# A change to a kernel

A Trainium2 kernel in raw Bass. Each change is traced through the code before it is run; then its result is given, and at the end why.

## The inputs

From the reference program:

~~~python
kernel_name = 'mk_macaron_d1_jaxref_r8_ea3c8a'
_drawn_inputs = setup_inputs
def setup_inputs(seed: int=0):
    np.random.seed(seed)
    _w = jnp.asarray
    def _L0_attn_setup():
        import jax, jax.numpy as jnp
        import numpy as np
        B, S, D_MODEL = (2, 256, 128)
        NUM_HEADS, ATTN_DIM = (16, 64)
        key = jax.random.key(seed)
        ks = jax.random.split(key, 9)
        scale = 1.0 / np.sqrt(D_MODEL)
        states = jax.random.normal(ks[0], (B, S, D_MODEL), dtype=jnp.float32)
        Wq = jax.random.normal(ks[1], (D_MODEL, NUM_HEADS * ATTN_DIM), dtype=jnp.float32) * scale
        bq = jnp.zeros((NUM_HEADS * ATTN_DIM,), dtype=jnp.float32)
        Wk = jax.random.normal(ks[2], (D_MODEL, NUM_HEADS * ATTN_DIM), dtype=jnp.float32) * scale
        bk = jnp.zeros((NUM_HEADS * ATTN_DIM,), dtype=jnp.float32)
        Wv = jax.random.normal(ks[3], (D_MODEL, NUM_HEADS * ATTN_DIM), dtype=jnp.float32) * scale
        bv = jnp.zeros((NUM_HEADS * ATTN_DIM,), dtype=jnp.float32)
        Wo = jax.random.normal(ks[4], (NUM_HEADS * ATTN_DIM, D_MODEL), dtype=jnp.float32) * scale
        bo = jnp.zeros((D_MODEL,), dtype=jnp.float32)
        return {'states': states, 'Wq': Wq, 'bq': bq, 'Wk': Wk, 'bk': bk, 'Wv': Wv, 'bv': bv, 'Wo': Wo, 'bo': bo}
    _L0_attn_in = _L0_attn_setup()
    def _L0_ffn_setup():
        import jax, jax.numpy as jnp
        import numpy as np
        B, S, D = (4, 256, 128)
        E = 8
        DFF = 512
        CAP_FACTOR = 1.25
        key = jax.random.key(seed)
        ks = jax.random.split(key, 4)
        std_gate = float(np.sqrt(0.1 / D))
        inputs = jax.random.normal(ks[0], (B, S, D), dtype=jnp.float32)
        gate_w = jax.random.normal(ks[1], (E, D), dtype=jnp.float32) * std_gate
        w1 = jax.random.normal(ks[2], (E, D, DFF), dtype=jnp.float32) * (1.0 / np.sqrt(D))
        b1 = jnp.zeros((E, DFF), dtype=jnp.float32)
        w2 = jax.random.normal(ks[3], (E, DFF, D), dtype=jnp.float32) * (1.0 / np.sqrt(DFF))
        b2 = jnp.zeros((E, D), dtype=jnp.float32)
        return {'inputs': inputs, 'gate_w': gate_w, 'w1': w1, 'b1': b1, 'w2': w2, 'b2': b2}
    _L0_ffn_in = _L0_ffn_setup()
    _d = {'L0_attn_states': _L0_attn_in['states'], 'L0_attn_Wq': _L0_attn_in['Wq'], 'L0_attn_bq': _L0_attn_in['bq'], 'L0_attn_Wk': _L0_attn_in['Wk'], 'L0_attn_bk': _L0_attn_in['bk'], 'L0_attn_Wv': _L0_attn_in['Wv'], 'L0_attn_bv': _L0_attn_in['bv'], 'L0_attn_Wo': _L0_attn_in['Wo'], 'L0_attn_bo': _L0_attn_in['bo'], 'L0_ffn_gate_w': _L0_ffn_in['gate_w'], 'L0_ffn_w1': _L0_ffn_in['w1'], 'L0_ffn_b1': _L0_ffn_in['b1'], 'L0_ffn_w2': _L0_ffn_in['w2'], 'L0_ffn_b2': _L0_ffn_in['b2']}
    _x0 = _d['L0_attn_states']
    _d['L0_attn_states'] = jax.random.normal(jax.random.fold_in(jax.random.key(seed), 1), (4, 512, 128), dtype=_x0.dtype)
    del _x0
    return _d
def setup_inputs(seed=0):
    import zlib
    import numpy as np
    out = dict(_drawn_inputs(seed))
    spreads = {'L0_attn_bq': (0.0, 0.685),
     'L0_attn_bk': (0.0, 0.8),
     'L0_attn_bv': (0.0, 0.1),
     'L0_attn_bo': (0.0, 0.1),
     'L0_ffn_b1': (0.0, 0.509),
     'L0_ffn_b2': (0.0, 0.385)}
    factors = {}
    for name, (base, spread) in spreads.items():
        noise = np.random.default_rng([zlib.crc32(name.encode()), seed]).standard_normal(out[name].shape)
        drawn = base * np.exp(spread * noise) if base else spread * noise
        out[name] = jnp.asarray(drawn.astype(out[name].dtype))
    for name, factor in factors.items():
        out[name] = (out[name] * factor).astype(out[name].dtype)
    return out
~~~

## The kernel

This version passes the check below. Parts that the changes do not touch are left out, as marked.

~~~python
from contextlib import ExitStack
import numpy as np
import concourse.bass as bass
from concourse import mybir
F32 = mybir.dt.float32
F16 = mybir.dt.float16
BF16 = mybir.dt.bfloat16
U32 = mybir.dt.uint32
# ... lines 9 to 22 stand in the diff
CAP = 320
SLOTS = E * CAP
DFF = 512
FT = DFF // P
NPAIR = 8
HD = 64
# ... lines 29 to 35 stand in the diff
POOL_LOWS = [(0, 0), (0, 1), (2, 0), (2, 1)]
V_LOWS = [(1, 0), (1, 1)]
X_STATS, X_APPLY, X_TURN = {0: 2, 1: 3}, {0: 1, 1: 2, 2: 3}, {1: 1, 2: 2, 3: 3}
B1_COL, BQ_COL, BK_COL, BO_COL, GW_COL, ROWS = 0, 32, 40, 48, 49, 57
class Steps:
    def __init__(self, eng, sem, base, total):
        self.eng, self.sem, self.base, self.total, self.k = eng, sem, base, total, 0
    def done(self, ins):
        self.k += 1
        ins.then_inc(self.sem, 1)
        self.eng.wait_ge(self.sem, self.base + self.k)
    def end(self):
        assert self.k == self.total, (self.k, self.total)
def macaron(nc, x_d, wq, bq, wk, bk, wv, bv, wo, bo, gate_w, w1, b1, w2, b2, out):
    ctx = ExitStack()
    with ctx:
        def sb(name, shape, dt):
            return ctx.enter_context(nc.sbuf_tensor(name, shape, dt))
# ... lines 54 to 57 left out
        disp = [nc.dram_tensor(f"disp{k}", [SLOTS + NTOK, ROW], F32, kind="Internal").ap() for k in range(2)]
        ytok = [nc.dram_tensor(f"ytok{k}", [NTOK + SLOTS, P], F32, kind="Internal").ap() for k in range(2)]
        x_v = x_d.rearrange("b s d -> (b s) d").rearrange("(t p) d -> p t d", p=P)
        out_v = out.rearrange("b s d -> (b s) d").rearrange("(t p) d -> p t d", p=P)
        y_v = [y[0:NTOK, :].rearrange("(t p) d -> p t d", p=P) for y in ytok]
        X = sb("X", [P, NT, P], F32)
        XN = sb("XN", [P, NT, ROW], F32)
# ... lines 65 to 69 left out
        Wf = sb("Wf", [P, 4096], F32)
# ... lines 71 to 74 left out
        b2bc = sb("b2bc", [P, E * P], F32)
        rows = sb("rows", [ROWS, P], F32)
        RT = sb("RT", [P, ROWS], F32)
        empty = sb("empty", [P, SLOTS // P, ROW], F32)
        identf = sb("identf", [P, P], F32)
        identb = sb("identb", [P, P], BF16)
        onesb = sb("onesb", [P, P], BF16)
        lower = sb("lower", [P, P], BF16)
        maskn = sb("maskn", [P, P], BF16)
        pick = sb("pick", [P, E], F32)
        ebase = sb("ebase", [P, E], F32)
        tok = sb("tok", [P, NT], F32)
        number = sb("number", [P, NT], U32)
# ... lines 88 to 93 stand in the diff
        r0 = sb("r0", [P, NT], F32)
        ra = sb("ra", [P, NT], F32)
        rb = sb("rb", [P, NT], F32)
# ... lines 97 to 110 left out
        base = sb("base", [P, NT], F32)
# ... lines 112 to 117 left out
        idx = sb("idx", [P, NT], U32)
        XE = [sb(f"XE{u}", [P, 3, ROW], F32) for u in range(2)]
        nxt = [sb(f"nxt{u}", [P, 3], U32) for u in range(2)]
        who = [sb(f"who{u}", [P, 3], U32) for u in range(2)]
# ... lines 122 to 126 left out
        am = sb("am", [P, 8], F32)
# ... lines 128 to 131 left out
        Pf = [[sb(f"Pf{h}", [P, 1280], F32) for h in range(2)], [Wf[:, 1280 * h:1280 * (h + 1)] for h in range(2)]]
        Tv = [sb("Tv", [P, GN], F32), Wf[:, 2560:2560 + GN]]
# ... lines 134 to 138 left out
        CT = sb("CT", [P, NPAIR, GN], F32)
        yT = sb("yT", [P, GN], F32)
# ... lines 141 to 151 stand in the diff
        S = {n: sem(n) for n in names}
        w1_in, w2_in = [S["w1_in0"], S["w1_in1"]], [S["w2_in0"], S["w2_in1"]]
        xe_in, y_sc = [S["xe_in0"], S["xe_in1"]], [S["y_sc0"], S["y_sc1"]]
        half = lambda h: slice(HD * h, HD * h + HD)
        gsem = [sem(f"gathered{g}") for g in range(NG)]
        x_in = [sem(f"x_in{k}") for k in range(NS)]
# ... lines 158 to 161 left out
        def score_bank(h, c):
            return sc[2 * h + (c == 1)]
        @block.sync
        def _(sp):
            def load_w1(e, u):
                sp.dma_start(W1[u][:], w1[bass.ds(e, 1), :, :].rearrange("a d f -> (a d) f")).then_inc(w1_in[u], 16)
            def load_w2(e, u):
                sp.dma_start(W2[u][:], w2[bass.ds(e, 1), :, :].rearrange("a (t p) d -> p (a t) d", p=P)).then_inc(w2_in[u], 16)
            def load_tokens(e, u, phase):
# ... lines 171 to 192 stand in the diff
                n0 = E * phase
                def first_layer(e, u):
                    sp.wait_ge(S["xe_ready"], n0 + e + 1)
                    load_tokens(e + 2, u, phase)
                    sp.wait_ge(S["h_ps"], FT * (n0 + e + 1))
                    load_w1(e + 2, u)
                def second_layer(e, u):
                    sp.wait_ge(S["y_ps"], n0 + e + 1)
                    load_w2(e + 2, u)
                first_layer(0, 0)
                with sp.Fori(0, E // 2 - 2) as ee:
# ... lines 204 to 210 left out
                for u in range(2):
                    sp.wait_ge(y_sc[u], 48 * (E // 2) * (phase + 1))
                for g in range(NG):
                    sp.dma_start(G[:, GT * g:GT * g + GT, :], y_v[phase][:, GT * g:GT * g + GT, :]).then_inc(gsem[g], 16)
            with sp.Fori(0, NG) as g:
                sp.wait_ge(S["combined"], NG + 1 + g)
                sp.dma_start(out_v[:, bass.ds(GT * g, GT), :], X[:, bass.ds(GT * g, GT), :]).then_inc(S["out_done"], 16)
# ... lines 218 to 246 stand in the diff
                pool.tensor_tensor(r0[:, a], ve[:, a], mhalf[:, a], ALU.pow).then_inc(S["rs_pow"], 1)
            def dispatch(n, phase, k0, tiles):
                pool.wait_ge(S["idx_ready"], n + 1)
                pool.sem_inc(S["passed"], 1)
                for t in range(k0, k0 + tiles):
                    pool.indirect_dma_start(disp[phase], bass.IndirectOffsetOnAxis(ap=idx[:, t:t + 1], axis=0),
                                            XN[:, t, :], None).then_inc(S["scattered"], 16)
            def experts(phase):
                with pool.Fori(0, E // 2) as ee:
                    for u in range(2):
                        pool.wait_ge(S["y_ready"], E * phase + 2 * ee + u + 1)
                        pool.sem_inc(S["passed"], 1)
                        for j in range(3):
# ... lines 260 to 276 stand in the diff
            def v_low(i, u):
                pool.wait_ge(S["v_hi"], i + 1)
# ... lines 279 to 291 left out
            def batch_inv_std(b):
                inv_std(NS + NG + b, 0, GT)
            def batch_dispatch(b):
                dispatch(NS + b, 1, 0, GT)
            inv_std(NS, 0, GT)
            inv_std(NS + 1, 0, GT)
            for r in range(NPAIR):
# ... lines 299 to 305 stand in the diff
                    batch_inv_std(0)
            with pool.Fori(2, NG) as b:
# ... lines 308 to 317 left out
        def _(act):
            act.sem_inc(S["yt"], 1)
            act.sem_inc(S["ct_ready"], 1)
            act.dma_start(rows[B1_COL:B1_COL + 32, :], b1.rearrange("e (t p) -> (e t) p", p=P)).then_inc(S["rows_in"], 16)
            act.dma_start(rows[BQ_COL:BQ_COL + 8, :], bq.rearrange("(r p) -> r p", p=P)).then_inc(S["rows_in"], 16)
# ... lines 323 to 334 stand in the diff
                        for ft in range(FT):
                            k = FT * (2 * ee + u) + ft
                            act.wait_ge(S["h_ps"], FT * E * phase + k + 1)
                            act.activation(hT[u][:, ft, :], hbank[ft][:, 0:CAP], ACT.Relu,
                                           bias=RT[:, bass.ds(B1_COL + k, 1)]).then_inc(S["h_ready"], 1)
            def copy_xt(n, g, ps):
                act.wait_ge(S["xt_ps"], n + 1)
                act.activation(xT[:, GN * g:GN * g + GN], ps[:], ACT.Copy).then_inc(S["xt_ready"], 1)
            def exp_logits(n, k0, tiles):
                act.wait_ge(S["dl_ready"], n + 1)
                act.activation(el[:, k0:k0 + tiles], dl[:, k0:k0 + tiles], ACT.Exp).then_inc(S["el_ready"], 1)
# ... lines 346 to 358 stand in the diff
                act.dma_start(bvf[32 * k:32 * k + 1, :], bv.rearrange("(a n) -> a n", a=1)).then_inc(S["bv_in"], 16)
            experts(0)
            split_x(0)
            unscale = am[:, 5:6]
            def tanh_qk(i, r):
# ... lines 364 to 367 left out
                act.activation(Tq[u][:], pj0[:], ACT.Tanh, bias=RT[:, BQ_COL + r:BQ_COL + r + 1], scale=unscale).then_inc(S["tq"], 1)
                act.wait_ge(S["k_ps"], i + 1)
                act.activation(Tk[u][:], pj1[:], ACT.Tanh, bias=RT[:, BK_COL + r:BK_COL + r + 1], scale=unscale).then_inc(S["tk"], 1)
            def tanh_v(i, u):
# ... lines 372 to 374 left out
                act.activation(Tv[u][:], pj0[:], ACT.Tanh, scale=unscale).then_inc(S["tv"], 1)
# ... lines 376 to 381 left out
            def exps(s, u, c):
                a, n, _ = CHUNKS[c]
                for h in range(2):
# ... lines 385 to 387 left out
                    act.activation(Pf[u][h][:, a:a + n], score_bank(h, c)[:, 0:n], ACT.Exp, scale=0.125,
                                   bias=pshift[:]).then_inc(S["exp_done"], 1)
            def copy_ct(t, r):
                act.wait_ge(S["ct_ps"], t + 1)
                act.activation(CT[:, r, :], tT[:], ACT.Copy).then_inc(S["ct_ready"], 1)
            def out_tanh(b, ps):
                act.wait_ge(S["wo_ps"], b + 1)
                act.activation(yT[:], ps[:], ACT.Tanh, bias=RT[:, BO_COL:BO_COL + 1]).then_inc(S["yt"], 1)
# ... lines 396 to 427 left out
        def _(pe):
            mm = nc.tensor.matmul
# ... lines 430 to 433 left out
            def logits(g, at, ps, done):
                for t in range(GT):
                    o = E * (GT * at + t)
                    last = mm(ps[:, o:o + E], xT[:, P * (GT * g + t):P * (GT * g + t) + P], RT[:, GW_COL:GW_COL + E],
                              start=True, stop=True)
                if done:
                    last.then_inc(S["logit_ps"], 1)
            def rank_tokens(n, k0, tiles, ps):
                pe.wait_ge(S["mask_ready"], n + 1)
                mm(ps[:, 0:tiles * E], lower[:], mask[:, k0:k0 + tiles, :].rearrange("p t e -> p (t e)"), start=True, stop=False)
                for t in range(tiles - 1):
                    mm(ps[:, E * (t + 1):tiles * E].rearrange("p (t e) -> p t e", e=E), onesb[:],
                       mask[:, k0 + t:k0 + t + 1, :].broadcast_to([P, tiles - 1 - t, E]), start=False, stop=t == tiles - 2)
                for t in range(tiles):
                    last = mm(ps[:, tiles * E:(tiles + 1) * E], onesb[:], mask[:, k0 + t, :], start=t == 0, stop=t == tiles - 1)
                last.then_inc(S["rank_ps"], 1)
            def experts(phase):
                def tokens(n, u, cnt):
                    pe.wait_ge(xe_in[u], 32 * (cnt + 1))
                    nc.tensor.transpose(tT[:, 0:P], XE[u][:, 0, 0:P], identf[:])
                    nc.tensor.transpose(tT[:, P:2 * P], XE[u][:, 1, 0:P], identf[:])
                    m = CAP - 2 * P
                    nc.tensor.transpose(tT[:, 2 * P:CAP], XE[u][0:m, 2, 0:P], identf[0:m, 0:m]).then_inc(S["xe_ps"], 1)
                def hidden(n, u, cnt, first=False):
                    pe.wait_ge(w1_in[u], 16 * (cnt + 1))
                    pe.wait_ge(S["xe_ready"], n + 1)
                    for ft in range(FT):
                        if not first:
                            pe.wait_ge(S["h_ready"], FT * (n - 1) + ft + 1)
                        mm(hbank[ft][:, 0:CAP], W1[u][:, P * ft:P * ft + P], xeT[:], start=True, stop=True).then_inc(S["h_ps"], 1)
                def outputs(n, u, cnt):
                    pe.wait_ge(w2_in[u], 16 * (cnt + 1))
                    ybank = (pj0, pj1)[u]
                    for j, m in enumerate((P, P, CAP - 2 * P)):
                        for ft in range(FT):
                            if j == 0:
                                pe.wait_ge(S["h_ready"], FT * n + ft + 1)
                            last = mm(ybank[0:m, P * j:P * j + P], hT[u][:, ft, P * j:P * j + m], W2[u][:, ft, :],
                                      start=ft == 0, stop=ft == FT - 1)
                    last.then_inc(S["y_ps"], 1)
                n0, c0 = E * phase, E // 2 * phase
# ... lines 475 to 482 left out
                        outputs(n, u, c0 + ee)
                hidden(n0 + E - 1, 1, c0 + E // 2 - 1)
# ... lines 485 to 515 stand in the diff
                if g:
                    pe.wait_ge(S["x_lo"], g)
                transpose_group(xa, tT, S["xa_ps"])
# ... lines 519 to 522 left out
            def qk(i, b, r):
# ... lines 524 to 528 left out
                for w, ps, done in ((0, pj0, "q_ps"), (1, pj1, "k_ps")):
                    if w and not first:
                        pe.wait_ge(S["tk"], i)
                    if w and r == 0 and not first:
                        pe.wait_ge(S["rank_read"], NS + b - 1)
                    for t, (wl, xl) in enumerate(TERMS):
                        last = mm(ps[:], wpart(w, wl, r), (XL if xl else XH)[:, bass.ds(GN * b, GN)],
                                  start=t == 0, stop=t == 2)
                    last.then_inc(S[done], 1)
            def v(i, b, r):
                pe.wait_ge(S["tq"], i + 1)
                for t in range(GT):
                    o = pj0[:, P * t:P * t + P]
                    for k, (wl, xl) in enumerate(TERMS):
                        mm(o, (XL if xl else XH)[:, bass.ds(GN * b + P * t, P)], wpart(2, wl, r), start=k == 0, stop=False)
                    last = mm(o, onesb[:], bvs[:, P * r:P * r + P], start=False, stop=True)
                last.then_inc(S["v_ps"], 1)
            def scores(s, u, c, bank_read=None):
# ... lines 547 to 557 left out
                for kt in kts:
                    o, w = KOFF[kt] - a, GN - P * kt
                    for h in range(2):
                        mm(score_bank(h, c)[:, o:o + w], Tk[u][half(h), P * kt:P * kt + P], Tq[u][half(h), P * kt:GN],
# ... lines 562 to 585 left out
            def context_t(t, u):
                pe.wait_ge(S["ctxn"], 2 * t + 2)
                tt_free(t)
                transpose_group(cn[u], tT, S["ct_ps"])
            def project_out(b, ps, first=0, end=NPAIR):
                tt_free(NPAIR * b + end)
                for r in range(first, end):
                    last = mm(ps[:], Wf[:, 3072 + P * r:3072 + P * r + P], CT[:, r, :], start=r == 0, stop=r == NPAIR - 1)
                if end == NPAIR:
                    last.then_inc(S["wo_ps"], 1)
            def turn_out(b):
                pe.wait_ge(S["yt"], b + 2)
                for t in range(GT):
                    last = nc.tensor.transpose(tT[:, P * t:P * t + P], yT[:, P * t:P * t + P], identf[:])
                last.then_inc(S["yt_ps"], 1)
            def turn_batch(b):
                pe.wait_ge(S["xn_ready"], NG + b + 1)
                transpose_group(XN, tT, S["xt_ps"])
            def route_logits(b, ps):
                pe.wait_ge(S["xt_ready"], NG + b + 1)
                logits(0, 0, ps, True)
            def rank_batch(b, ps):
                rank_tokens(NS + b, 0, GT, ps)
            def step(b, r, project=True, score=True, mix=True, turn=True, early=None, late=None, end=None,
# ... lines 610 to 630 left out
                if late:
                    pe.wait_ge(S["tk"], i + 1)
                    late()
                if mix:
                    context(i - 2, u, 1)
                if end:
                    pe.wait_ge(S["exp_done"], 6 * (i - 1) + 3)
# ... lines 638 to 643 stand in the diff
                     tt_read=(S["x_lo"], NG) if r == 3 else None)
            with pe.Fori(1, NG) as b:
                early = {3: lambda: project_out(b - 1, tT), 4: lambda: turn_out(b - 1), 6: lambda: turn_batch(b - 1)}
# ... lines 647 to 649 left out
                late = {7: lambda: rank_batch(b - 1, pj1)}
                end = {6: lambda: route_logits(b - 1, sc[1])}
                c1_read = {7: (S["dl_ready"], NS + b)}
                for r in range(NPAIR):
                    step(b, r, early=early.get(r), late=late.get(r), end=end.get(r),
                         c1_read=c1_read.get(r), tt_read=tt_read.get(r))
            step(NG, 0, project=False)
            pairs = NPAIR * NG
            pe.wait_ge(S["rank_read"], NS + NG - 1)
            project_out(NG - 1, pj1, 0, 6)
# ... lines 660 to 662 left out
            project_out(NG - 1, pj1, 6, 7)
            context_t(pairs - 1, 1)
            project_out(NG - 1, pj1, 7, 8)
# ... lines 666 to 668 left out
            route_logits(NG - 1, sc[1])
            rank_batch(NG - 1, sc[3])
            experts(1)
        @block.vector
        def _(dve):
            cnt = {"ln": 0}
            def ln_stats(n, first_tile, k0, tiles):
                s = Steps(dve, S["stat_step"], 2 * n, 2)
                dve.memset(spare[:], 0.0)
                for t in range(tiles):
                    last = dve.bn_stats(st[:, k0 + t, :], X[:, bass.ds(first_tile + t, 1), :].rearrange("p a d -> p (a d)"))
                s.done(last)
                dve.memset(spare[:], 0.0)
                for t in range(k0, k0 + tiles):
                    last = dve.bn_aggr(mv[:, t, :], st[:, t, :])
                s.done(last)
                a = slice(k0, k0 + tiles)
                dve.tensor_scalar(ve[:, a], mv[:, a, 1], EPS, None, ALU.add).then_inc(S["var_ready"], 1)
                s.end()
            def ln_scale(n, k0, tiles):
                s = Steps(dve, S["scale_step"], 3 * n, 3)
                dve.wait_ge(S["rs_pow"], n + 1)
                a = slice(k0, k0 + tiles)
# ... lines 692 to 694 left out
                s.end()
            def ln_apply(dst, first_tile, k0, tiles, done):
                for t in range(tiles):
                    xt = X[:, bass.ds(first_tile + t, 1), :].rearrange("p a d -> p (a d)")
# ... lines 699 to 705 stand in the diff
                dve.wait_ge(S["logit_ps"], n + 1)
                s.done(dve.tensor_reduce(mx[:, a], lg, X_AXIS, ALU.max))
                dve.tensor_tensor(dl[:, a], lg, wide(mx), ALU.subtract).then_inc(S["dl_ready"], 1)
                dve.wait_ge(S["dl_ready"], n + 1)
                s.done(dve.tensor_scalar(m0[:, a], dl[:, a], 0.0, None, ALU.is_equal))
# ... lines 711 to 717 stand in the diff
                dve.wait_ge(S["mask_ready"], n + 1)
                dve.tensor_tensor(bases[:, a], every(ebase), mask[:, a], ALU.mult)
                dve.wait_ge(S["rank_ps"], n + 1)
                s.done(dve.tensor_tensor(pos[:, a], ps[:, 0:tiles * E].rearrange("p (t e) -> p t e", e=E), every(carry), ALU.add))
                dve.tensor_reduce(base[:, a], bases[:, a], X_AXIS, ALU.add)
                dve.tensor_tensor(carry[:], carry[:], ps[:, tiles * E:(tiles + 1) * E], ALU.add).then_inc(S["rank_read"], 1)
                s.done(dve.tensor_tensor(ranks[:, a], pos[:, a], mask[:, a], ALU.mult))
                s.done(dve.tensor_reduce(rank[:, a], ranks[:, a], X_AXIS, ALU.add))
                dve.tensor_scalar(keep[:, a], rank[:, a], float(CAP), None, ALU.is_le)
                s.done(dve.tensor_tensor(slot[:, a], rank[:, a], base[:, a], ALU.add))
# ... lines 728 to 733 stand in the diff
                s.done(dve.scalar_tensor_tensor(wts[:, tiles_at], pr[:, a], 0.5, keep[:, a], ALU.mult, ALU.mult))
                s.end()
            def experts(phase):
                m = CAP - 2 * P
                def tokens(n, u, cnt):
                    dve.wait_ge(xe_in[u], 32 * (cnt + 1))
                    dve.tensor_copy(nxt[u][:, 0:2], XE[u][:, 0:2, P:ROW].rearrange("p j a -> p (j a)").bitcast(U32))
                    dve.tensor_copy(nxt[u][0:m, 2:3], XE[u][0:m, 2, P:ROW].bitcast(U32))
                    dve.wait_ge(S["xe_ps"], n + 1)
                    dve.tensor_copy(xeT[:], tT[:, 0:CAP]).then_inc(S["xe_ready"], 1)
                def keep_numbers(n, u, cnt):
# ... lines 745 to 748 left out
                    dve.tensor_copy(who[u][0:m, 2:3], nxt[u][0:m, 2:3]).then_inc(S["kept"], 1)
                def outputs(n, e, u):
                    yb = (pj0, pj1)[u]
                    dve.wait_ge(S["y_ps"], n + 1)
                    bias = b2bc[:, bass.ds(P * e, P)]
                    dve.tensor_tensor(Y[u][:, 0:2, :], yb[:, 0:2 * P].rearrange("p (j d) -> p j d", j=2),
                                      bias.unsqueeze(1).broadcast_to([P, 2, P]), ALU.add)
# ... lines 756 to 762 stand in the diff
                                             ALU.subtract).then_inc(S["w_split"], 1)
                n0, c0 = E * phase, E // 2 * phase
                tokens(n0, 0, c0)
                tokens(n0 + 1, 1, c0)
                def pair(ee, last):
                    for u in range(2):
                        e = 2 * ee + u
                        keep_numbers(n0 + e, u, c0 + ee)
                        if not last:
                            dve.wait_ge(S["kept"], n0 + e + 1)
                            tokens(n0 + e + 2, u, c0 + ee + 1)
                        if phase == 0:
# ... lines 775 to 780 left out
            def combine(phase, g):
                dve.wait_ge(gsem[g], 16 * (phase + 1))
                for t in range(GT * g, GT * g + GT):
                    last = dve.scalar_tensor_tensor(X[:, t, :], G[:, t, :], wts[:, t:t + 1], X[:, t, :], ALU.mult, ALU.add)
                last.then_inc(S["combined"], 1)
            dve.memset(carry[:], 0.0).then_inc(S["carry0"], 1)
            def first_stats(k):
                dve.wait_ge(x_in[k], 16)
                ln_stats(k, FIRST[k][0], *FIRST[k])
            def first_apply(k):
                t0, tiles = FIRST[k]
# ... lines 792 to 826 stand in the diff
            s.done(dve.tensor_scalar(am[:, 5:6], am[:, 3:4], 2.0 ** -14, None, ALU.mult))
            s.end()
            dve.wait_ge(S["b2_in"], 16)
            experts(0)
            dve.wait_ge(S["bv_in"], 48)
            dve.wait_ge(S["bvs_zero"], 1)
            s = Steps(dve, S["bv_ready"], 0, 8)
            s.done(dve.tensor_scalar(bvr, bvf[:], am[:, 4:5], None, ALU.mult))
# ... lines 835 to 841 left out
            s.end()
            def x_stats(g):
                combine(0, g)
                dve.wait_ge(S["combined"], g + 1)
                ln_stats(NS + g, GT * g, 0, GT)
            def x_apply(g):
                ln_scale(NS + g, 0, GT)
# ... lines 849 to 851 left out
            def x_low(g):
                dve.wait_ge(S["x_hi"], g + 1)
                dve.tensor_tensor(XL[:, GN * g:GN * g + GN], tT[:], XH[:, GN * g:GN * g + GN], ALU.subtract).then_inc(S["x_lo"], 1)
# ... lines 855 to 871 left out
            def normalise(c, u, h):
                heads = cx[:, 0:GT * (HD + 1)].rearrange("p (t d) -> p t d", d=HD + 1)
# ... lines 874 to 880 left out
            def step(b, r, score=True, mix=True, turn=True, between=None, late=None):
# ... lines 882 to 892 left out
                if late:
                    late()
# ... lines 895 to 897 left out
            def add_out(b):
                dve.wait_ge(S["yt_ps"], b + 1)
                xg = X[:, bass.ds(GT * b, GT), :]
                dve.tensor_tensor(xg, xg, tT[:].rearrange("p (t d) -> p t d", d=P), ALU.add).then_inc(S["x_added"], 1)
                dve.wait_ge(S["x_added"], b + 1)
            def norm_batch(n, g):
                ln_scale(NS + NG - 1 + n, 0, GT)
                dve.wait_ge(S["scattered"], 16 * (NT + GT * g))
                dve.tensor_copy(XN[:, 0:GT, P:ROW].rearrange("p t a -> p (t a)").bitcast(U32), number[:, bass.ds(GT * g, GT)])
# ... lines 907 to 914 left out
                if r in X_STATS:
                    x_stats(X_STATS[r])
# ... lines 917 to 931 stand in the diff
            normalise(NPAIR * NG - 2, 0, 1)
            normalise(NPAIR * NG - 1, 1, 0)
            normalise(NPAIR * NG - 1, 1, 1)
# ... lines 935 to 943 stand in the diff
_INS = ["L0_attn_states", "L0_attn_Wq", "L0_attn_bq", "L0_attn_Wk", "L0_attn_bk", "L0_attn_Wv", "L0_attn_bv",
        "L0_attn_Wo", "L0_attn_bo", "L0_ffn_gate_w", "L0_ffn_w1", "L0_ffn_b1", "L0_ffn_w2", "L0_ffn_b2"]
# ... lines 946 to 958 left out
~~~

## The check

Each version is built for the chip and then run in the instruction-level simulator with its race detector on. The run must end, and the outputs must be finite and agree with the reference within bounds. A version can fail by a data race, a semaphore race, a deadlock, NaN or inf, wrong values, a read of memory that it has not written, or a refusal by the build. The simulator fills memory that was never written with NaN and refuses most reads of bytes that still belong to an earlier tile.

## Change 1, to the kernel above

~~~diff
--- before.py
+++ after.py
@@ -9,14 +9,13 @@
 ALU = mybir.AluOpType
 ACT = mybir.ActivationFunctionType
 X_AXIS = mybir.AxisListType.X
-ABSMAX = bass.bass_isa.ReduceOp.max
 P = 128
 NTOK = 2048
 NT = 16
 GT = 4
 NG = NT // GT
 GN = GT * P
-FIRST = ((0, 4), (4, 4), (8, 8))
+FIRST = tuple((GT * g, GT) for g in range(NG))
 NS = len(FIRST)
 ROW = P + 1
 E = 8
@@ -29,7 +28,8 @@
 EPS = 1e-5
 NEG = -30000.0
 LN_PSHIFT = float(np.log(16.0))
-ROUTE_STEPS = 13
+CHOOSE_STEPS, PLACE_STEPS, WEIGHT_STEPS = 4, 6, 3
+WPART = 3072 // E
 KOFF = [0, 512, 1024, 896]
 CHUNKS = [(0, 512, [0]), (512, 512, [1, 3]), (1024, 256, [2])]
 ORDER = [(c, h) for c in range(3) for h in range(2)]
@@ -88,6 +88,8 @@
         mhalf = sb("mhalf", [P, NT], F32)
         pshift = sb("pshift", [P, 1], F32)
         spare = sb("spare", [P, 1], F32)
+        onesf = sb("onesf", [1, P], F32)
+        amr = sb("amr", [1, 1], F32)
         st = sb("st", [P, NT, 6], F32)
         mv = sb("mv", [P, NT, 2], F32)
         ve = sb("ve", [P, NT], F32)
@@ -141,11 +143,11 @@
         sc = [bank(f"sc{i}") for i in range(4)]
         pj0, pj1, cx, tT = bank("pj0"), bank("pj1"), bank("cx"), bank("tT")
         hbank = sc
-        names = """w_in rows_in b2_in bv_in slots_empty consts bvs_zero bv_zero pool_const rt_ps rt_ready
+        names = """w_in wo_in rows_in b2_in bv_in slots_empty ytok_zero consts bvs_zero bv_zero pool_const rt_ps rt_ready
             carry0 stat_step scale_step var_ready rs_pow xn_ready xa_ready xa_ps xt_ps xt_ready
-            logit_ps dl_ready el_ready mask_ready rank_ps rank_read route_step idx_ready scattered
+            logit_ps dl_ready el_ready mask_ready rank_ps rank_read choose_step place_step weight_step idx_ready scattered
             w1_in0 w1_in1 w2_in0 w2_in1 xe_in0 xe_in1 xe_ps xe_ready h_ps h_ready y_ps y_ready y_sc0 y_sc1
-            kept combined passed amax amax_all wscale bv_ready w_split w_ready
+            kept combined passed amax amax_t amax_row amax_all wscale bv_ready w_split w_ready
             q_ps k_ps v_ps tq tk tv v_hi v_lo
             s_ps exp_done p_hi p_lo_v p_lo_p ctx_ps rden_ready ctxn ct_ps ct_ready wo_ps yt yt_ps x_added
             x_hi x_lo out_done""".split()
@@ -171,22 +173,30 @@
                 d = disp[phase]
                 sp.dma_start(XE[u][:, 0:2, :], d[bass.ds(e * CAP, 2 * P), :].rearrange("(p j) d -> p j d", j=2)).then_inc(xe_in[u], 16)
                 sp.dma_start(XE[u][0:CAP - 2 * P, 2, :], d[bass.ds(e * CAP + 2 * P, CAP - 2 * P), :]).then_inc(xe_in[u], 16)
-            def fill(phase):
+            def fill_slots(phase):
                 sp.dma_start(disp[phase][0:SLOTS, :].rearrange("(p j) d -> p j d", p=P), empty[:]).then_inc(S["slots_empty"], 16)
-                sp.dma_start(ytok[phase][0:NTOK, :].rearrange("(p j) d -> p j d", p=P), empty[:, 0:NT, 0:P]).then_inc(S["slots_empty"], 16)
+            def fill_tokens(phase):
+                sp.dma_start(ytok[phase][0:NTOK, :].rearrange("(p j) d -> p j d", p=P), empty[:, 0:NT, 0:P]).then_inc(S["ytok_zero"], 16)
             for k, (t0, tiles) in enumerate(FIRST):
                 sp.dma_start(X[:, t0:t0 + tiles, :], x_v[:, t0:t0 + tiles, :]).then_inc(x_in[k], 16)
             for phase in range(2):
                 if phase:
                     sp.wait_ge(S["y_ps"], E)
+                    fill_slots(1)
+                    fill_tokens(1)
                 else:
-                    sp.wait_ge(S["consts"], 2)
-                    fill(0)
+                    sp.wait_ge(S["consts"], 1)
+                    fill_slots(0)
+                    for k, w in enumerate((wq, wk, wv)):
+                        sp.dma_start(Wf[:, 1024 * k:1024 * (k + 1)], w).then_inc(S["w_in"], 16)
                 for u in range(2):
                     load_w1(u, u)
                     load_w2(u, u)
-                if phase:
-                    fill(1)
+                if not phase:
+                    fill_tokens(0)
+                    sp.dma_start(b2bc[:], b2.rearrange("e d -> (e d)").partition_broadcast(P)).then_inc(S["b2_in"], 16)
+                    sp.dma_start(Wf[:, 3072:4096].rearrange("p (r d) -> p r d", d=P),
+                                 wo.rearrange("(r p) d -> p r d", p=P)).then_inc(S["wo_in"], 16)
                 sp.wait_ge(S["scattered"], 16 * NT * (phase + 1))
                 load_tokens(0, 0, phase)
                 load_tokens(1, 1, phase)
@@ -218,29 +228,25 @@
             sp.wait_ge(S["out_done"], 16 * NG)
         @block.gpsimd
         def _(pool):
-            pool.memset(mhalf[:], -0.5)
+            pool.memset(empty[:], 0.0).then_inc(S["pool_const"], 1)
             pool.memset(identf[:], 0.0).then_inc(S["pool_const"], 1)
-            pool.memset(identb[:], 0.0).then_inc(S["pool_const"], 1)
-            pool.memset(onesb[:], 1.0).then_inc(S["pool_const"], 1)
-            pool.memset(maskn[:], 0.0).then_inc(S["pool_const"], 1)
+            pool.wait_ge(S["pool_const"], 1)
+            pool.iota(empty[:, :, P:ROW].bitcast(U32), [[1, SLOTS // P], [1, 1]], base=NTOK,
+                      channel_multiplier=SLOTS // P).then_inc(S["consts"], 1)
+            pool.wait_ge(S["pool_const"], 2)
+            pool.affine_select(out=identf[:], in_=identf[:], compare_op=ALU.not_equal, fill=1.0, base=0,
+                               pattern=[[-1, P]], channel_multiplier=1).then_inc(S["consts"], 1)
+            pool.memset(mhalf[:], -0.5).then_inc(S["pool_const"], 1)
             pool.memset(lower[:], 1.0).then_inc(S["pool_const"], 1)
-            pool.wait_ge(S["pool_const"], 5)
-            for m in (identf, identb):
-                pool.affine_select(out=m[:], in_=m[:], compare_op=ALU.not_equal, fill=1.0, base=0,
-                                   pattern=[[-1, P]], channel_multiplier=1)
-            pool.affine_select(out=maskn[:], in_=maskn[:], compare_op=ALU.is_ge, fill=NEG, base=0,
-                               pattern=[[1, P]], channel_multiplier=-1)
+            pool.memset(onesb[:], 1.0)
+            pool.memset(onesf[:], 1.0)
+            pool.wait_ge(S["pool_const"], 4)
             pool.affine_select(out=lower[:], in_=lower[:], compare_op=ALU.is_ge, fill=0.0, base=0,
                                pattern=[[1, P]], channel_multiplier=-1)
             pool.iota(pick[:], [[-1, E]], base=E, channel_multiplier=0, allow_small_or_imprecise_dtypes=True)
             pool.iota(ebase[:], [[CAP, E]], base=-1, channel_multiplier=0, allow_small_or_imprecise_dtypes=True)
             pool.iota(tok[:], [[P, NT]], base=SLOTS, channel_multiplier=1, allow_small_or_imprecise_dtypes=True)
-            pool.iota(number[:], [[P, NT]], base=0, channel_multiplier=1)
-            pool.memset(pshift[:], LN_PSHIFT).then_inc(S["consts"], 1)
-            pool.memset(empty[:], 0.0).then_inc(S["pool_const"], 1)
-            pool.wait_ge(S["pool_const"], 6)
-            pool.iota(empty[:, :, P:ROW].bitcast(U32), [[1, SLOTS // P], [1, 1]], base=NTOK,
-                      channel_multiplier=SLOTS // P).then_inc(S["consts"], 1)
+            pool.iota(number[:], [[P, NT]], base=0, channel_multiplier=1).then_inc(S["consts"], 1)
             def inv_std(n, k0, tiles):
                 a = slice(k0, k0 + tiles)
                 pool.wait_ge(S["var_ready"], n + 1)
@@ -260,17 +266,26 @@
                             m = min(P, CAP - P * j)
                             pool.indirect_dma_start(ytok[phase], bass.IndirectOffsetOnAxis(ap=who[u][0:m, j:j + 1], axis=0),
                                                     Y[u][0:m, j, :], None).then_inc(y_sc[u], 16)
-            for k, (t0, tiles) in enumerate(FIRST):
-                inv_std(k, t0, tiles)
+            inv_std(0, *FIRST[0])
+            inv_std(1, *FIRST[1])
             pool.memset(bvf[:], 0.0).then_inc(S["bv_zero"], 1)
+            inv_std(2, *FIRST[2])
             pool.memset(bvs[:], 0.0).then_inc(S["bvs_zero"], 1)
+            inv_std(3, *FIRST[3])
+            pool.memset(identb[:], 0.0).then_inc(S["pool_const"], 1)
+            pool.memset(maskn[:], 0.0).then_inc(S["pool_const"], 1)
+            pool.memset(pshift[:], LN_PSHIFT)
             for u in range(2):
                 pool.memset(Vh[u][:, :, :, HD:HD + 1], 1.0)
-            pool.wait_ge(S["slots_empty"], 32)
+            pool.wait_ge(S["slots_empty"], 16)
             for k, (t0, tiles) in enumerate(FIRST):
                 dispatch(k, 0, t0, tiles)
-            pool.wait_ge(S["amax"], 1)
-            pool.partition_all_reduce(am[:, 1:2], am[:, 0:1], P, ABSMAX).then_inc(S["amax_all"], 1)
+            pool.wait_ge(S["pool_const"], 6)
+            pool.affine_select(out=identb[:], in_=identb[:], compare_op=ALU.not_equal, fill=1.0, base=0,
+                               pattern=[[-1, P]], channel_multiplier=1)
+            pool.affine_select(out=maskn[:], in_=maskn[:], compare_op=ALU.is_ge, fill=NEG, base=0,
+                               pattern=[[1, P]], channel_multiplier=-1).then_inc(S["consts"], 1)
+            pool.wait_ge(S["ytok_zero"], 16)
             experts(0)
             def low(dst, src, hi, done):
                 pool.tensor_tensor(dst, src, hi, ALU.subtract).then_inc(done, 1)
@@ -299,7 +314,8 @@
                 step(0, r, score=r > 0)
                 if r in X_STATS:
                     inv_std(NS + X_STATS[r], 0, GT)
-            pool.wait_ge(S["slots_empty"], 64)
+            pool.wait_ge(S["slots_empty"], 32)
+            pool.wait_ge(S["ytok_zero"], 32)
             for r in range(NPAIR):
                 step(1, r)
                 if r == 4:
@@ -323,12 +339,8 @@
             act.dma_start(rows[BK_COL:BK_COL + 8, :], bk.rearrange("(r p) -> r p", p=P)).then_inc(S["rows_in"], 16)
             act.dma_start(rows[BO_COL:BO_COL + 1, :], bo.rearrange("(r p) -> r p", p=P)).then_inc(S["rows_in"], 16)
             act.dma_start(rows[GW_COL:GW_COL + 8, :], gate_w).then_inc(S["rows_in"], 16)
-            act.dma_start(b2bc[:], b2.rearrange("e d -> (e d)").partition_broadcast(P)).then_inc(S["b2_in"], 16)
             act.wait_ge(S["rt_ps"], 1)
             act.activation(RT[:], pj0[:, 0:ROWS], ACT.Copy).then_inc(S["rt_ready"], 1)
-            for k, w in enumerate((wq, wk, wv)):
-                act.dma_start(Wf[:, 1024 * k:1024 * (k + 1)], w).then_inc(S["w_in"], 16)
-            act.dma_start(Wf[:, 3072:4096].rearrange("p (r d) -> p r d", d=P), wo.rearrange("(r p) d -> p r d", p=P)).then_inc(S["w_in"], 16)
             def experts(phase):
                 with act.Fori(0, E // 2) as ee:
                     for u in range(2):
@@ -346,13 +358,11 @@
             def split_x(g):
                 act.wait_ge(S["xa_ps"], g + 1)
                 act.activation(XH[:, GN * g:GN * g + GN], tT[:], ACT.Copy).then_inc(S["x_hi"], 1)
-            copy_xt(0, 0, sc[0])
-            copy_xt(1, 1, sc[1])
-            exp_logits(0, *FIRST[0])
-            copy_xt(2, 2, sc[0])
-            copy_xt(3, 3, sc[1])
-            exp_logits(1, *FIRST[1])
-            exp_logits(2, *FIRST[2])
+            for g in range(NG):
+                copy_xt(g, g, sc[g % 2])
+                if g:
+                    exp_logits(g - 1, *FIRST[g - 1])
+            exp_logits(NG - 1, *FIRST[NG - 1])
             for k in range(3):
                 if k == 0:
                     act.wait_ge(S["bv_zero"], 1)
@@ -485,31 +495,41 @@
                 outputs(n0 + E - 2, 0, c0 + E // 2 - 1)
                 pe.wait_ge(S["y_ready"], n0 + E - 2)
                 outputs(n0 + E - 1, 1, c0 + E // 2 - 1)
-            pe.wait_ge(S["consts"], 1)
+            pe.wait_ge(S["consts"], 2)
             pe.wait_ge(S["rows_in"], 80)
             nc.tensor.transpose(pj0[:, 0:ROWS], rows[:], identf[0:ROWS, 0:ROWS]).then_inc(S["rt_ps"], 1)
             pe.wait_ge(S["rt_ready"], 1)
-            lbank, rbank = (pj0, cx, sc[2]), (pj1, sc[3], tT)
+            lbank, rbank = (pj0, cx, sc[2], pj0), (pj1, sc[3], tT, pj1)
             def turn_first(g):
                 pe.wait_ge(S["xn_ready"], g + 1)
                 if g >= 2:
                     pe.wait_ge(S["xt_ready"], g - 1)
                 transpose_group(XN[:, GT * g:GT * g + GT], sc[g % 2], S["xt_ps"])
-            def first_logits(g, k):
-                t0, tiles = FIRST[k]
+            def first_logits(g):
                 pe.wait_ge(S["xt_ready"], g + 1)
-                logits(g, g - t0 // GT, lbank[k], GT * (g + 1) == t0 + tiles)
+                if g == 3:
+                    pe.wait_ge(S["dl_ready"], 1)
+                logits(g, 0, lbank[g], True)
+            def first_rank(g):
+                if g == 3:
+                    pe.wait_ge(S["rank_read"], 1)
+                rank_tokens(g, *FIRST[g], rbank[g])
             turn_first(0)
-            first_logits(0, 0)
+            first_logits(0)
             turn_first(1)
-            first_logits(1, 1)
-            rank_tokens(0, *FIRST[0], rbank[0])
+            first_rank(0)
+            first_logits(1)
+            first_rank(1)
             turn_first(2)
+            first_logits(2)
             turn_first(3)
-            first_logits(2, 2)
-            rank_tokens(1, *FIRST[1], rbank[1])
-            first_logits(3, 2)
-            rank_tokens(2, *FIRST[2], rbank[2])
+            first_rank(2)
+            first_logits(3)
+            first_rank(3)
+            pe.wait_ge(S["amax"], 1)
+            nc.tensor.transpose(cx[0:1, 0:P], am[:, 0:1], identf[:]).then_inc(S["amax_t"], 1)
+            pe.wait_ge(S["amax_row"], 1)
+            mm(cx[:, P:P + 1], onesf[:], amr[:], start=True, stop=True).then_inc(S["amax_all"], 1)
             experts(0)
             def norm_x(g):
                 pe.wait_ge(S["xa_ready"], g + 1)
@@ -638,6 +658,8 @@
                     end()
             pe.wait_ge(S["w_split"], E)
             pe.wait_ge(S["bv_ready"], 8)
+            pe.wait_ge(S["consts"], 4)
+            pe.wait_ge(S["wo_in"], 16)
             for r in range(NPAIR):
                 turned = r in X_TURN
                 step(0, r, score=r > 0, mix=r > 1, turn=r > 2, early=(lambda: norm_x(X_TURN[r])) if turned else None,
@@ -699,7 +721,8 @@
                     last = dve.tensor_scalar(dst[:, t, 0:P], xt, mv[:, k0 + t, 0:1], rstd[:, k0 + t:k0 + t + 1],
                                              ALU.subtract, ALU.mult)
                 last.then_inc(done, 1)
-            def choose(s, n, k0, tiles, ps):
+            def choose(n, k0, tiles, ps):
+                s = Steps(dve, S["choose_step"], CHOOSE_STEPS * n, CHOOSE_STEPS)
                 a = slice(k0, k0 + tiles)
                 lg = ps[:, 0:tiles * E].rearrange("p (t e) -> p t e", e=E)
                 wide = lambda v: v[:, a].unsqueeze(2).broadcast_to([P, tiles, E])
@@ -711,7 +734,9 @@
                 s.done(dve.tensor_tensor(ms[:, a], m0[:, a], pick[:].unsqueeze(1).broadcast_to([P, tiles, E]), ALU.mult))
                 s.done(dve.tensor_reduce(m2[:, a], ms[:, a], X_AXIS, ALU.max))
                 dve.tensor_tensor(mask[:, a], ms[:, a], wide(m2), ALU.is_equal).then_inc(S["mask_ready"], 1)
-            def place(s, n, first_tile, k0, tiles, ps):
+                s.end()
+            def place(n, first_tile, k0, tiles, ps):
+                s = Steps(dve, S["place_step"], PLACE_STEPS * n, PLACE_STEPS)
                 a = slice(k0, k0 + tiles)
                 every = lambda v: v[:].unsqueeze(1).broadcast_to([P, tiles, E])
                 tiles_at = bass.ds(first_tile, tiles)
@@ -728,6 +753,11 @@
                 s.done(dve.tensor_tensor(sd[:, a], slot[:, a], tok[:, tiles_at], ALU.subtract))
                 s.done(dve.tensor_tensor(sk[:, a], sd[:, a], keep[:, a], ALU.mult))
                 dve.tensor_tensor(idx[:, a], sk[:, a], tok[:, tiles_at], ALU.add).then_inc(S["idx_ready"], 1)
+                s.end()
+            def weigh(n, first_tile, k0, tiles):
+                s = Steps(dve, S["weight_step"], WEIGHT_STEPS * n, WEIGHT_STEPS)
+                a = slice(k0, k0 + tiles)
+                tiles_at = bass.ds(first_tile, tiles)
                 dve.wait_ge(S["el_ready"], n + 1)
                 s.done(dve.tensor_reduce(se[:, a], el[:, a], X_AXIS, ALU.add))
                 s.done(dve.reciprocal(pr[:, a], se[:, a]))
@@ -756,7 +786,7 @@
                     dve.tensor_tensor(Y[u][0:m, 2, :], yb[0:m, 2 * P:3 * P], b2bc[0:m, bass.ds(P * e, P)],
                                       ALU.add).then_inc(S["y_ready"], 1)
                 def split_weights(e):
-                    part = bass.ds(512 * e, 512)
+                    part = bass.ds(WPART * e, WPART)
                     dve.tensor_scalar(WH[:, part], Wf[:, part], am[:, 4:5], None, ALU.mult).then_inc(S["w_ready"], 1)
                     dve.wait_ge(S["w_ready"], e + 1)
                     dve.scalar_tensor_tensor(WL[:, part], Wf[:, part], am[:, 4:5], WH[:, part], ALU.mult,
@@ -792,35 +822,42 @@
                 ln_scale(k, t0, tiles)
                 for t in range(t0, t0 + tiles, GT):
                     ln_apply(XN[:, t:t + GT], t, t, GT, S["xn_ready"])
-            steps = [Steps(dve, S["route_step"], ROUTE_STEPS * k, ROUTE_STEPS) for k in range(NS)]
             def first_choose(k):
-                choose(steps[k], k, *FIRST[k], (pj0, cx, sc[2])[k])
+                choose(k, *FIRST[k], (pj0, cx, sc[2], pj0)[k])
             def first_place(k):
-                place(steps[k], k, FIRST[k][0], *FIRST[k], (pj1, sc[3], tT)[k])
+                place(k, FIRST[k][0], *FIRST[k], (pj1, sc[3], tT, pj1)[k])
             first_stats(0)
             first_stats(1)
             first_apply(0)
-            first_stats(2)
             first_apply(1)
-            dve.wait_ge(S["consts"], 2)
+            dve.wait_ge(S["consts"], 3)
             dve.wait_ge(S["carry0"], 1)
             dve.tensor_copy(XN[:, :, P:ROW].rearrange("p t a -> p (t a)").bitcast(U32), number[:])
+            first_stats(2)
             first_choose(0)
-            first_apply(2)
+            first_stats(3)
             first_place(0)
             first_choose(1)
+            first_apply(2)
             first_place(1)
+            first_apply(3)
             first_choose(2)
             first_place(2)
+            first_choose(3)
+            first_place(3)
+            for k in range(NS):
+                weigh(k, FIRST[k][0], *FIRST[k])
             dve.memset(carry[:], 0.0).then_inc(S["carry0"], 1)
-            dve.wait_ge(S["w_in"], 64)
+            dve.wait_ge(S["w_in"], 48)
             s = Steps(dve, S["wscale"], 0, 8)
-            s.done(dve.tensor_reduce(am[:, 0:1], Wf[:], X_AXIS, ALU.max))
-            s.done(dve.tensor_reduce(am[:, 6:7], Wf[:], X_AXIS, ALU.min))
+            s.done(dve.tensor_reduce(am[:, 0:1], Wf[:, 0:3072], X_AXIS, ALU.max))
+            s.done(dve.tensor_reduce(am[:, 6:7], Wf[:, 0:3072], X_AXIS, ALU.min))
             s.done(dve.tensor_scalar(am[:, 7:8], am[:, 6:7], -1.0, None, ALU.mult))
             dve.tensor_tensor(am[:, 0:1], am[:, 0:1], am[:, 7:8], ALU.max).then_inc(S["amax"], 1)
+            dve.wait_ge(S["amax_t"], 1)
+            dve.tensor_reduce(amr[:], cx[0:1, 0:P], X_AXIS, ALU.max).then_inc(S["amax_row"], 1)
             dve.wait_ge(S["amax_all"], 1)
-            s.done(dve.tensor_scalar(am[:, 2:3], am[:, 1:2], 1e-30, None, ALU.max))
+            s.done(dve.tensor_scalar(am[:, 2:3], cx[:, P:P + 1], 1e-30, None, ALU.max))
             s.done(dve.tensor_scalar(am[:, 3:4].bitcast(U32), am[:, 2:3].bitcast(U32), 0x7F800000, None, ALU.bitwise_and))
             s.done(dve.reciprocal(am[:, 6:7], am[:, 3:4]))
             s.done(dve.tensor_scalar(am[:, 4:5], am[:, 6:7], 2.0 ** 14, None, ALU.mult))
@@ -917,15 +954,14 @@
             dve.wait_ge(S["carry0"], 2)
             def batch_stats(b):
                 ln_stats(NS + NG + b, GT * b, 0, GT)
-            def batch_place(b, s, ps):
-                place(s, NS + b, GT * b, 0, GT, ps)
+            def batch_place(b, ps):
+                place(NS + b, GT * b, 0, GT, ps)
+                weigh(NS + b, GT * b, 0, GT)
             with dve.Fori(1, NG) as b:
                 for r in range(NPAIR):
-                    if r == 7:
-                        s = Steps(dve, S["route_step"], ROUTE_STEPS * (NS + b - 1), ROUTE_STEPS)
                     step(b, r, between={4: lambda: add_out(b - 1), 5: lambda: norm_batch(b, b - 1),
-                                        7: lambda: choose(s, NS + b - 1, 0, GT, sc[1])}.get(r),
-                         late=(lambda: batch_place(b - 1, s, pj1)) if r == 7 else None)
+                                        7: lambda: choose(NS + b - 1, 0, GT, sc[1])}.get(r),
+                         late=(lambda: batch_place(b - 1, pj1)) if r == 7 else None)
                     if r == 4:
                         batch_stats(b - 1)
             step(NG, 0)
@@ -935,9 +971,8 @@
             add_out(NG - 1)
             batch_stats(NG - 1)
             norm_batch(NG, NG - 1)
-            s = Steps(dve, S["route_step"], ROUTE_STEPS * (NS + NG - 1), ROUTE_STEPS)
-            choose(s, NS + NG - 1, 0, GT, sc[1])
-            batch_place(NG - 1, s, sc[3])
+            choose(NS + NG - 1, 0, GT, sc[1])
+            batch_place(NG - 1, sc[3])
             experts(1)
             for g in range(NG):
                 combine(1, g)
~~~

### Trace

1. Hunks in order.
- Constants: `FIRST` becomes four groups of 4 tiles, so `NS`=4. The route steps split 4/6/3, and `WPART`=384.
- Buffers `onesf` [1,128] and `amr` [1,1] are added. Semaphores `wo_in`, `ytok_zero`, `choose_step`, `place_step`, `weight_step`, `amax_t` and `amax_row` are added.
- SP: the fill is split in two. Wq/Wk/Wv, b2 and wo loads move here from ACT, and the phase 1 fill moves before the weight loads.
- Pool: constants are reordered, with `consts` now reaching 4 and `pool_const` 6. The all-reduce is gone.
- ACT: DMAs are removed and the xT copies and exps run in a loop.
- PE: four routing groups. The maximum goes through `cx`. Waits for `consts` 4 and `wo_in` are added.
- DVE: `choose`, `place` and `weigh` each own a counter. The first routing is reordered, the weight split is narrower, and the batch calls are adapted.

2. Do the Pool constants arrive in time? `pool_const` increments are: empty 1, identf 2, mhalf 3, lower 4, identb 5, maskn 6. The waits are 1, 2, 4 and 6, each after its memset in the same FIFO queue. The iota into `empty` waits 1, and the identf select waits 2. `consts` increments are: empty iota 1, identf 2, number iota 3, maskn select 4. SP waits 1 before reading `empty`, and PE waits 2 before using `identf`.

3. `onesb` and `onesf` carry no increment. Who orders them for PE? They precede the `number` iota, which raises `consts` to 3. DVE executes `dve.wait_ge(S["consts"], 3)` before `first_choose(0)`. PE's first `onesb` use follows `mask_ready`, and its `onesf` use follows `amax`; both come from DVE later. `pick`, `ebase`, `tok` and `number` are covered likewise. `mhalf` is covered for Pool by its own wait for 4.

4. `identb`, `maskn`, `pshift` and the `Vh` ones are late. All precede the maskn select on the Pool queue, and PE has `pe.wait_ge(S["consts"], 4)` before its first attention step. ACT reads `pshift` in `exps` on score banks that PE fills after that wait. The bodies of `transpose_group` and of the `s_ps` wait are left out; `transpose_group` acts on the F32 `XN` in the early phase, and which identity it takes is not printed.

5. Routing trace for a deadlock.
- DVE: stats 0, stats 1, apply 0, apply 1, stats 2. Pool's `inv_std(0)` and `inv_std(1)` need only `var_ready` 1 and 2.
- PE: turn 0, logits 0 (`xt_ready` 1), turn 1, then rank 0 waits `mask_ready` 1, supplied by choose 0, which needs `logit_ps` 1.
- DVE stats 3, place 0 (`rank_ps` 1), choose 1 (`logit_ps` 2, issued by PE right after rank 0), apply 2 (`rs_pow` 3), place 1.
- PE rank 1, turn 2 (`xn_ready` 3, `xt_ready` 1), logits 2 (`xt_ready` 3). ACT reaches `copy_xt(2)` after exp 0, which needs `dl_ready` 1, long met.
- DVE apply 3, choose 2. PE turn 3, rank 2 (`mask_ready` 3), logits 3 (`xt_ready` 4). ACT copies group 3 after exp 1, needing `dl_ready` 2.
- place 2, choose 3, rank 3, place 3; then exp 3 with `dl_ready` 4, and `weigh` 0 to 3. No cycle appears.

6. Are reused banks free? Group 3 logits use `pj0` again: `dl_ready` 1 is incremented by the second and last read of group 0's logits, and the earlier max is already waited by `s.done`. Group 3 ranks use `pj1`: `rank_read` 1 sits on the last read of group 0, with `pos` waited before by place step 1. sc[0] and sc[1] are guarded by `xt_ready` g-1: turn 2 waits 1, turn 3 waits 2. `pj0` was read by ACT for `RT`, and PE waited `rt_ready`. `cx`, `sc[3]`, `sc[2]` and `tT` each have one group. `experts(0)` on PE waits `xe_in`, which follows `scattered` 256 and therefore `idx_ready` 4, so DVE's reads of `tT`, `pj0` and `pj1` are over.

7. Accumulation in `rank_tokens`: the totals' `start` clears the bank's bits only after the prefix sums at columns 0:32 are finished, so nothing adds to them again. Tiles=4 gives widths 24, 16, 8 for the broadcasts.

8. Step counts. `choose`: mx, m0, ms, m2 = 4. `place`: pos, ranks, rank, slot, sd, sk = 6. `weigh`: se, pr, wts = 3. All match the constants. Bases for n=0..3 are contiguous, then n=`NS+b` gives 4,5,6 in the loop and 7 at the end; `batch_place` receives b-1 and `choose` receives `NS + b - 1`, the same n. `weigh` reads `keep`, written before slot's `s.done`, so the same-engine read is waited.

9. The change `NS` 3→4 shifts counts. Printed uses (`dl_ready` NS+b, `rank_read` NS+b-1, `inv_std(NS + ...)`, `dispatch(NS + b`, `ln_scale(NS + NG - 1 + n`) follow `NS`. At b=1, r=0 qk waits `rank_read` 4: exactly the first four. `passed` now gets four initial increments; ACT's batch exps are in lines left out and remain unseen.

10. Maximum path. `w_in` gets 3×16=48 and DVE waits 48, the full sum. DVE reduces `Wf[:, 0:3072]`, so wo need not be present. PE transposes `am[:, 0:1]` [128,1] into `cx[0:1, 0:P]`, fp32 to PSUM, with a full identity: legal. `cx` held group 1's logits, read before `mask_ready` 2. DVE reads the row after `amax_t` and writes `amr`. PE multiplies `onesf` [1,128] by `amr` [1,1] after `amax_row`: K=1, M=128, N=1, output column 128. Each partition obtains 1.0×max. The later `am[:, 2:3]` op waits `amax_all` and has one PSUM input. The steps number 3+5=8, as declared. `am[:, 1:2]` has no printed reader left.

11. Is the narrower scale right? The value is masked to its exponent, and the scale maps maximum magnitude below 2^15, so FP16 halves stay finite. Parts 384e for e=0..7 cover 0..3071, exactly the Q, K and V columns. `project_out` reads `Wf` at 3072 and up unscaled, so wo needs no split. `wpart` is left out, but is called only with w of 0 to 2. `Pf[1]` and `Tv[1]` lie in 0:3072, clear of wo.

12. New wo ordering: PE no longer gets it through `w_split`, but `pe.wait_ge(S["wo_in"], 16)` stands before all `project_out`. `b2bc` keeps `b2_in` 16, waited by DVE before `experts(0)`.

13. Fills. Pool waits `slots_empty` 16 before scattering into disp0 and `ytok_zero` 16 before `experts(0)`. Both DMAs are issued ahead of SP's `scattered` wait, so no cycle. Phase 1 fills come after `y_ps` 8; Pool's dispatches precede any `y_ps`, so the wait for `slots_empty` 16 is over. For `ytok_zero`, `y_ps` 8 implies `y_ready` 6; whether DVE's reuse of `Y` waits on `y_sc` is in left-out lines, though reuse of the two `Y` buffers requires it. Pool then waits 32 and 32 before batch dispatch.

14. Growth is 512+4 bytes plus padding; the total cannot be formed. PE, DVE and Pool operands added are legal: Pool touches only SBUF.

15. Nothing found fails. The riskiest new access is group 3's PE write into `pj0`/`pj1`, closed by `pe.wait_ge(S["dl_ready"], 1)` and `pe.wait_ge(S["rank_read"], 1)`; next is the read of `cx` column 128, closed by `amax_all`. Remaining doubt lies in lines left out. The forecast is a pass.

Verdict before the run: it passes the check (chance of passing: 85 in 100).

### Result

The version passed the check. It also gave the right result on a Trainium2 chip.

## Why change 1 passed

A near version failed with a data race:

~~~text
RaceCondition: Single-core race (core 0)
READ(onesf) without proper synchronization with prior op WRITE(onesf) which is Pool instruction #24, but this READ is only synchronized with Pool instructions through #23.
Prior Instruction I-324 :  PL Memset out=[dt.float32@onesf_set:[[128, 1], [1, 128]]] mode=Const constant=1065353216  update:S[pool_const]++1
Current Instruction I-1953 :  PE Matmult wait:S[amax_row]>=1 out=[dt.float32@cx_set+128:[[512, 128], [1, 1]]] in=[dt.float32@amr_set:[[1, 1], [1, 1]], dt.float32@onesf_set:[[128, 1], [1, 128]]] start_tensor_calc=True stop_tensor_calc=True tile_size=(32, 128) tile_position=(0, 0)  update:S[amax_all]++1
~~~

From that version to this one:

~~~diff
--- before.py
+++ after.py
@@ -240,4 +240,5 @@
             pool.memset(lower[:], 1.0).then_inc(S["pool_const"], 1)
             pool.memset(onesb[:], 1.0)
+            pool.memset(onesf[:], 1.0)
             pool.wait_ge(S["pool_const"], 4)
             pool.affine_select(out=lower[:], in_=lower[:], compare_op=ALU.is_ge, fill=0.0, base=0,
@@ -272,5 +273,4 @@
             pool.memset(bvs[:], 0.0).then_inc(S["bvs_zero"], 1)
             inv_std(3, *FIRST[3])
-            pool.memset(onesf[:], 1.0).then_inc(S["pool_const"], 1)
             pool.memset(identb[:], 0.0).then_inc(S["pool_const"], 1)
             pool.memset(maskn[:], 0.0).then_inc(S["pool_const"], 1)
@@ -281,5 +281,5 @@
             for k, (t0, tiles) in enumerate(FIRST):
                 dispatch(k, 0, t0, tiles)
-            pool.wait_ge(S["pool_const"], 7)
+            pool.wait_ge(S["pool_const"], 6)
             pool.affine_select(out=identb[:], in_=identb[:], compare_op=ALU.not_equal, fill=1.0, base=0,
                                pattern=[[-1, P]], channel_multiplier=1)
~~~

The easiest break is PE's first read of `onesf`, `mm(cx[:, P:P + 1], onesf[:], amr[:], ...)`. `pool.memset(onesf[:], 1.0)` raises no semaphore, and PE waits on no Pool semaphore for it directly. It holds by a chain. The memset precedes `pool.iota(number[:], ...)` on the Pool queue, and that iota raises `consts` to 3. DVE passes `dve.wait_ge(S["consts"], 3)` well before it raises `amax` and `amax_row`, and PE waits for both.

The rule comes from the message: a reader is ordered only with Pool instructions up to the last one that its waits reach.

In the near version the memset stood after `inv_std(3, *FIRST[3])`. DVE's last Pool-dependent wait before `amax_row` was `rs_pow` 4, so the chain likely ended at that `pow`, #23; the memset was #24. Its `pool_const` increment was awaited only by Pool, through `pool.wait_ge(S["pool_const"], 7)`, and PE's `pe.wait_ge(S["consts"], 4)` comes after the read. The message names I-324 and I-1953. With the increment gone, six remain and the wait is for 6.

The other new risks also close: group 3's reuse of `pj0` and `pj1` by `dl_ready` 1 and `rank_read` 1, and the late wo load by `wo_in` 16.

The trace in hindsight. The forecast was right. Step 3 decided it: it asked who orders `onesf` for PE and closed it with `consts` 3 through DVE and `amax`. Step 15 ranked the `pj0`/`pj1` reuse as riskiest and did not list `onesf`, the place where the near version broke.

Step 4 left open which identity `transpose_group` takes, and step 13 DVE's wait on `y_sc`, which it inferred from buffer reuse. Both rest on left-out lines. The checker's pass shows no fault there in this version, without showing those lines. The simulator pass and the chip result are separate facts, and both were good.

To carry over. When a constant feeds a new matmul in a raw Bass kernel, find the last compute instruction on the writing engine whose increment the reader's chain of waits reaches, and check that the constant's write stands at or before it. An increment on the write orders nothing for a reader whose chain never waits for it.
